# A change to a kernel

A Trainium2 kernel in raw Bass. Each change is traced through the code before it is run; then its result is given, and at the end why.

## The inputs

From the reference program:

~~~python
kernel_name = 'mk_perceiver_d1_seqx_r2_b8b0c0'
~~~

The reference program's inputs, by name, type and shape:

~~~text
x: float32 [32, 32, 512]
ctx_1024: float32 [32, 257, 512]
L0_attn_wq_w: float32 [512, 512]
L0_attn_wq_b: float32 [512]
L0_attn_wk_w: float32 [512, 512]
L0_attn_wk_b: float32 [512]
L0_attn_wv_w: float32 [512, 512]
L0_attn_wv_b: float32 [512]
L0_attn_wo_w: float32 [512, 512]
L0_attn_wo_b: float32 [512]
L0_ffn_wg: float32 [64, 512]
L0_ffn_shared_w1: float32 [3072, 512]
L0_ffn_shared_w2: float32 [512, 1536]
L0_ffn_expert_w1: float32 [64, 3072, 512]
L0_ffn_expert_w2: float32 [64, 512, 1536]
~~~

## The kernel

This version passes the check below. Parts that the changes do not touch are left out, as marked.

~~~python
from contextlib import ExitStack
import concourse.bass as bass
from concourse import mybir
F32 = mybir.dt.float32
F32R = mybir.dt.float32r
BF16 = mybir.dt.bfloat16
I32 = mybir.dt.int32
ALU = mybir.AluOpType
ACT = mybir.ActivationFunctionType
AX = mybir.AxisListType
P = 128
B = 32
SQ = 32
SK = 257
D = 512
G = D // P
DH = 32
T = B * SQ
TT = T // P
# ... lines 20 to 22 left out
J = FFN // P
# ... lines 24 to 26 left out
CW = UP + D
# ... lines 28 to 30 left out
HALF = T // 2
# ... lines 32 to 36 left out
NB = FFN // D
NP = NE * NB
UNIT = G * D
# ... lines 40 to 42 left out
HELD = 5
R = RING + MORE
SLOTS = tuple((LOW + 2 + i) % RING for i in range(RING)) + tuple(range(RING, R))
# ... lines 46 to 53 stand in the diff
    def settle(self):
        self.eng.wait_ge(self.sem, self.n)
    def then(self, ins):
        self.did(ins)
        self.settle()
def tile_stats(dve, X, stats, mv, t, ready, n, stats_done):
    dve.wait_ge(ready, n)
    dve.bn_stats(stats[:, t, :], X[:, t, :]).then_inc(stats_done, 1)
    dve.wait_ge(stats_done, 2 * t + 1)
    dve.bn_aggr(mv[:, t, :], stats[:, t, :]).then_inc(stats_done, 1)
def layernorm_tiles(dve, X, XN, mv, small, xn_ready, first, end):
    for t in range(first, end):
        dve.tensor_scalar(XN[:, t, :], X[:, t, :], mv[:, t, 0:1], small[:, 1, t:t + 1],
                          ALU.subtract, ALU.mult).then_inc(xn_ready, 1)
def variance(dve, mv, small, done, first, end):
    done.then(dve.tensor_scalar(small[:, 0, first:end], mv[:, first:end, 1], EPS, None, ALU.add))
def inverse_std(act, small, ln_done, taken, std_ready, given, first, end):
    var, r = small[:, 0, first:end], small[:, 1, first:end]
    act.wait_ge(ln_done, taken)
    act.activation(r, var, ACT.Ln).then_inc(std_ready, 1)
    act.wait_ge(std_ready, given + 1)
    act.activation(r, r, ACT.Exp, scale=-0.5).then_inc(std_ready, 1)
def refine(dve, small, done, std_ready, given, first, end):
    var, r, a = small[:, 0, first:end], small[:, 1, first:end], small[:, 2, first:end]
    dve.wait_ge(std_ready, given + 2)
    done.then(dve.tensor_tensor(a, r, r, ALU.mult))
    done.then(dve.tensor_tensor(a, a, var, ALU.mult))
    done.then(dve.tensor_scalar(a, a, -0.5, 1.5, ALU.mult, ALU.add))
    done.then(dve.tensor_tensor(r, r, a, ALU.mult))
REFINED = 5
def layernorm(dve, X, XN, mv, small, done, std_ready, xn_ready, first=0, end=TT):
    variance(dve, mv, small, done, 0, TT)
    refine(dve, small, done, std_ready, 0, 0, TT)
    layernorm_tiles(dve, X, XN, mv, small, xn_ready, first, end)
def program(nc, x, ctx_k, ctx_v, ctx_l, wq, wk, wv, wo, bq, bk, bv, bo, wg, shared, experts, out):
    root = ExitStack()
    with root:
        def allocator(stack):
            def sb(name, shape, dt=F32):
                return stack.enter_context(nc.sbuf_tensor(name, shape, dt))
            return sb
        def sem(name):
            return root.enter_context(nc.semaphore(name))
        sb = allocator(root)
        ps = root.enter_context(nc.psum_tensor("ps", [P, 8, 512], F32))
        xn_dram = nc.dram_tensor("xn_scratch", [T, D], F32, kind="Internal").ap()
        X = sb("X", [P, TT, D])
        ident = sb("ident", [P, P])
        stats = sb("stats", [P, TT, 6])
        mv = sb("mv", [P, TT, 2])
        small = sb("small", [P, 3, TT])
# ... lines 105 to 110 left out
        weights = root.enter_context(ExitStack())
        sb = allocator(weights)
        W = sb("W", [P, 4, G, D])
# ... lines 114 to 122 stand in the diff
            PR = sb("a_PR", [P, 3, G, SK + 1])
            PT = sb("a_PT", [P, 2, 2, G, P])
            AT = sb("a_AT", [P, 2, 2 * G, P])
            VL = sb("a_VL", [P, 2, D])
            LK = sb("a_LK", [P, D])
            OT = sb("a_OT", [P, D])
# ... lines 129 to 136 left out
            stats1 = sem("a_stats1")
# ... lines 138 to 140 left out
            ln_done = sem("a_ln_done")
            std_ready = sem("a_std_ready")
            xn_ready = sem("a_xn_ready")
            xt_psum = sem("a_xt_psum")
# ... lines 145 to 151 left out
            spread_done = sem("a_spread_done")
            t_done = sem("a_t_done")
# ... lines 154 to 162 left out
            back_taken = sem("a_back_taken")
            x1_ready = sem("a_x1_ready")
            LV = 3
            def tile_ending(b, lag):
                return (b - lag) // 4 if b >= lag + 3 and (b - lag) % 4 == 3 and (b - lag) // 4 < TT else None
            def sums(t):
                return ps[:, 7, 256 + 32 * (t % 2):288 + 32 * (t % 2)].rearrange("p (c v) -> p c v", v=2)
# ... lines 170 to 176 stand in the diff
                    tiles = slice(PARTS[i], PARTS[i + 1])
                    sp.dma_start(X[:, tiles, :], x_dram[:, tiles, :]).then_inc(x_in[i], 16)
                def keys(b):
# ... lines 180 to 186 left out
                def last_row(b):
                    if b >= 8 and b % 4 == 0:
                        sp.wait_ge(lk_ready, b // 4 - 1)
                    sp.dma_start(VL[SQ * (b % 4):SQ * (b % 4) + SQ, b // 4 % 2, :], ctx_l[b:b + 1, :].to_broadcast([SQ, D])).then_inc(vl_in[b // 4 % 2], 16)
# ... lines 191 to 196 left out
                for b in range(B):
                    if b + 4 < B:
                        keys(b + 4)
# ... lines 200 to 206 stand in the diff
                for i, v in enumerate((bv, bo)):
                    sp.dma_start(bvo[:, i, :], v.to_broadcast([P, D])).then_inc(w_in, 16)
            @block.gpsimd
            def _(pool):
                pool.memset(ident[:, :], 0.0).then_inc(made, 1)
                pool.memset(place[:, :, :, :], 0.0).then_inc(made, 1)
                pool.wait_ge(made, 2)
                pool.affine_select(out=ident[:, :], in_=ident[:, :], compare_op=ALU.not_equal, fill=1.0, base=0,
# ... lines 215 to 222 left out
                def spread(b):
# ... lines 224 to 226 left out
                    pool.tensor_tensor(PL[:, b % 2, :, :, :],
                                       PR[:, b % 3, :, SK - 1:SK + 1].rearrange("p g (o v) -> p g o v", o=1).to_broadcast([P, G, 4, 2]),
                                       place[:, :, :, :], ALU.mult).then_inc(spread_done, 1)
                def add_last(t):
# ... lines 231 to 238 left out
                    pool.tensor_tensor(X[:, t, :], X[:, t, :], LK[:, :], ALU.add).then_inc(last_added, 1)
                pool.wait_ge(made, 2 + 4 * G)
                for b in range(B + 5):
                    if 1 <= b <= B:
# ... lines 243 to 247 left out
            def _(pe):
                def turn_tokens(t):
                    pe.wait_ge(xn_ready, t + 1)
                    if t >= 1:
                        pe.wait_ge(xt_copied, t)
                    if t >= 3:
                        pe.wait_ge(back_taken, 2 * (t - 2))
                    for g in range(G):
                        last = pe.transpose(ps[:, 6, g * P:(g + 1) * P], XN[:, t, g * P:(g + 1) * P], ident[:, :])
                    last.then_inc(xt_psum, 1)
                def scores(b):
# ... lines 259 to 262 left out
                    at = slice(SQ * b, SQ * (b + 1))
                    for g in range(G):
                        if b >= 1:
                            pe.wait_ge(exp_done, 4 * (b - 1) + g + 1)
                        for h in range(4):
                            r = slice(32 * h, 32 * h + 32)
                            c = h ^ g
                            last = pe.matmul(ps[32 * c:32 * c + 32, g, 0:SK], XT[r, g, at], K[r, i, g, :], start=True, stop=True,
# ... lines 271 to 273 left out
                def turn(b):
# ... lines 275 to 277 left out
                    for g in range(G):
                        for k in range(2):
                            last = pe.transpose(ps[:, 4 + k, g * P:(g + 1) * P], PR[:, b % 3, g, k * P:(k + 1) * P], ident[:, :])
                    last.then_inc(t_done, 1)
# ... lines 282 to 293 left out
                def to_tokens(b):
                    t, j = b // 4, b % 4
                    pe.wait_ge(spread_done, b + 1)
# ... lines 297 to 301 left out
                def turn_back(t, half):
                    pe.wait_ge(at_ready, 4 * t + 4)
                    pe.wait_ge(xt_copied, min(t + 3, TT))
                    if 2 * t + half >= 1:
                        pe.wait_ge(back_taken, 2 * t + half)
                    for g in range(G):
                        last = pe.transpose(ps[:, 6, g * P:(g + 1) * P], AT[:, t % 2, 2 * g + (half ^ (g % 2)), :], ident[:, :])
# ... lines 309 to 315 stand in the diff
                        pe.wait_ge(at_ready, min(b - LV, B))
                    weighed = tile_ending(b - 1, 2)
                    if weighed is not None:
                        pe.wait_ge(lw_ready, weighed + 1)
                    if 2 <= b < B + 2:
                        to_tokens(b - 2)
                    if LV <= b < B + LV:
# ... lines 323 to 334 stand in the diff
                    act.wait_ge(xt_psum, t + 1)
                    act.activation(XT[:, :, t * P:(t + 1) * P], ps[:, 6, :].rearrange("p (g n) -> p g n", g=G),
                                   ACT.Copy, scale=SCALE).then_inc(xt_copied, 1)
                def copy_turned(b):
                    act.wait_ge(t_done, b + 1)
                    if b >= 2:
                        act.wait_ge(pv_done, b - 1)
                    act.activation(PT[:, b % 2, :, :, :].rearrange("p k g n -> p (k g n)"),
                                   ps[:, 4:6, :].rearrange("p k n -> p (k n)"), ACT.Copy).then_inc(pt_ready, 1)
                act.add_instruction(mybir.InstLoadActFuncSet(name=nc.get_next_instruction_name(), act_func_set_id=LN_EXP))
                for t in range(2):
# ... lines 346 to 351 stand in the diff
                        copy_tokens(b // 4 + 1)
                    for g in range(G if b < B else 0):
                        act.wait_ge(nm_done, 2 * b + g // 2 + 1)
                        if b >= 3 and g == 0:
                            act.wait_ge(t_done, b - 2)
                            act.wait_ge(spread_done, b - 2)
                        act.activation(PR[:, b % 3, g, 0:SK], ps[:, g, 0:SK], ACT.Exp, bias=nm[:, b % 2, g:g + 1],
                                       accum_out=PR[:, b % 3, g, SK:SK + 1]).then_inc(exp_done, 1)
# ... lines 360 to 365 stand in the diff
                def measure(t):
                    part = max(i for i in range(4) if PARTS[i] <= t)
                    tile_stats(dve, X, stats, mv, t, x_in[part], 16, stats0)
                    dve.wait_ge(stats0, 2 * t + 2)
                    variance(dve, mv, small, done, t, t + 1)
                def normalise(t):
                    layernorm_tiles(dve, X, XN, mv, small, xn_ready, t, t + 1)
                for t in range(2):
                    measure(t)
                    refine(dve, small, done, std_ready, 2 * t, t, t + 1)
                    normalise(t)
                def make_fold():
                    dve.wait_ge(ident_ready, 1)
                    dve.tensor_reduce(fold[:, :], ident[:, :].rearrange("p (c q) -> p q c", c=4), AX.X, ALU.add).then_inc(fold_made, 1)
# ... lines 380 to 386 left out
                def largest(b, half):
                    k, gs = b % 2, slice(2 * half, 2 * half + 2)
# ... lines 389 to 391 left out
                    dve.tensor_reduce(nm[:, k, gs], ps[:, gs, 0:SK], AX.X, ALU.max, negate=True).then_inc(nm_done, 1)
# ... lines 393 to 399 left out
                def take_back(t, half):
# ... lines 401 to 404 left out
                    dve.tensor_tensor(halved(OT[:, :], half), halved(ps[:, 6, :], half),
                                      rs[:, t % 2, :].rearrange("p (c w o) -> p c w o", w=2, o=1)[:, :, half, :].to_broadcast([P, H // 2, DH]),
                                      ALU.mult).then_inc(back_taken, 1)
                def add_attended(t):
                    dve.wait_ge(back_taken, 2 * t + 2)
# ... lines 410 to 415 stand in the diff
                        largest(b, 1)
                    if b == 0:
                        make_fold()
# ... lines 419 to 421 left out
                    if ahead < TT and b % 4 == 2:
                        refine(dve, small, done, std_ready, 2 * ahead, ahead, ahead + 1)
                    if ahead < TT and b % 4 == 3:
                        normalise(ahead)
                    if LV <= b < B + LV:
                        place_out(b - LV)
# ... lines 428 to 430 left out
                    for half in range(2):
                        t = tile_ending(b, LV + 1 + half)
                        if t is not None:
# ... lines 434 to 447 stand in the diff
            mask = sb("b_mask", [1, 1, T], BF16)
            ones = sb("b_ones", [1, P], BF16)
            S = sb("b_S", [P, 2, 4 * G, SQ])
            PT = sb("b_PT", [P, 2, G, 4, P])
            ATh = sb("b_ATh", [P, 2, G, P], F32R)
# ... lines 453 to 473 stand in the diff
            s_done = sem("b_s_done")
            soft = sem("b_soft")
# ... lines 476 to 478 left out
            t_done = sem("b_t_done")
            pt_ready = sem("b_pt_ready")
            pv_done = sem("b_pv_done")
            ath_done = sem("b_ath_done")
            atl_done = sem("b_atl_done")
# ... lines 484 to 532 stand in the diff
                    else:
                        pe.wait_ge(wl_done, 2)
                        pe.wait_ge(k_copied, 8)
# ... lines 536 to 542 stand in the diff
                        pe.wait_ge(ones_made, 1)
                        pe.wait_ge(mask_ready, 2)
                    if t >= 2:
# ... lines 546 to 548 left out
                    for g in range(G):
                        for b in range(4):
                            at = slice(t * P + b * SQ, t * P + (b + 1) * SQ)
                            c = g * P + b * SQ
                            for h in range(4):
                                r = slice(32 * h, 32 * h + 32)
                                last = pe.matmul(ps[r, t % 2, c:c + SQ], QT[r, g, at], KT[r, g, at],
                                                 start=False, stop=(g == 3 and b == 3), skip_group_check=True)
                    last.then_inc(s_done, 1)
                def turn(t):
# ... lines 559 to 561 left out
                    for g in range(G):
                        last = pe.transpose(ps[:, 2, g * P:(g + 1) * P], S[:, t % 2, 4 * g:4 * g + 4, :].rearrange("p b n -> p (b n)"), ident[:, :])
                    last.then_inc(t_done, 1)
                def values(t):
# ... lines 566 to 569 left out
                    for g in range(G):
                        for h in range(4):
                            r = slice(32 * h, 32 * h + 32)
# ... lines 573 to 576 left out
                def project_out(t):
                    pe.wait_ge(atl_done, t + 1)
                    pe.wait_ge(wl_done, 3)
                    if t >= 2:
                        pe.wait_ge(o_added, t - 1)
# ... lines 582 to 598 stand in the diff
                        scores(t)
                    if 1 <= t < TT:
                        turn(t - 1)
# ... lines 602 to 607 left out
            @block.scalar
            def _(act):
                def weights_high(i):
                    if i >= VALUE:
                        act.wait_ge(qk_psum, 12 if i == VALUE else 16)
                    act.activation(pair(i)[0], whole(i), ACT.Copy).then_inc(wh_done, 1)
                def attended_high(t):
                    act.wait_ge(pv_done, t + 1)
# ... lines 616 to 638 stand in the diff
                    if t >= 2:
                        attended_high(t - 2)
                    if 1 <= t <= TT:
                        if t == 1:
                            act.wait_ge(zeroed, 1)
                        act.wait_ge(t_done, t)
                        if t >= 3:
                            act.wait_ge(pv_done, t - 2)
                        for b in range(4):
                            r = slice(SQ * b, SQ * b + SQ)
                            act.activation(PT[r, (t - 1) % 2, :, b, :], ps[r, 2, :].rearrange("p (g n) -> p g n", g=G), ACT.Copy).then_inc(pt_ready, 1)
                    if t < TT:
                        act.wait_ge(sub_done, t + 1)
                        act.activation(S[:, t % 2, :, :], S[:, t % 2, :, :], ACT.Exp, scale=SCALE).then_inc(exp_done, 1)
            @block.vector
# ... lines 654 to 672 stand in the diff
                        n = 8 * half + 4 + o
                        dve.wait_ge(qk_psum, n + 1)
                        dve.tensor_scalar(KT[:, o, half * HALF:half * HALF + HALF], ps[:, 4 + n % 4, :], bqk[:, 1, o:o + 1], None,
                                          ALU.add).then_inc(k_copied, 1)
# ... lines 677 to 679 left out
                def shift(t):
                    dve.wait_ge(s_done, t + 1)
                    scored = ps[:, t % 2, :].rearrange("p (c n) -> p c n", n=SQ)
                    chain.then(dve.tensor_reduce(mx[:, :], scored, AX.X, ALU.max))
                    if t >= 2:
                        dve.wait_ge(t_done, t - 1)
                    dve.tensor_tensor(S[:, t % 2, :, :], scored, bc(mx), ALU.subtract).then_inc(sub_done, 1)
                def normalise(t):
                    dve.wait_ge(exp_done, t + 1)
                    chain.then(dve.tensor_reduce(sm[:, :], S[:, t % 2, :, :], AX.X, ALU.add))
                    chain.then(dve.reciprocal(sm[:, :], sm[:, :]))
                    dve.tensor_tensor(S[:, t % 2, :, :], S[:, t % 2, :, :], bc(sm), ALU.mult).then_inc(pr_ready, 1)
                def take_attended(t):
                    dve.wait_ge(pv_done, t + 1)
                    dve.wait_ge(ath_done, t + 1)
                    dve.tensor_tensor(ATl[:, t % 2, :, :], ps[:, 3, :].rearrange("p (g n) -> p g n", g=G), ATh[:, t % 2, :, :],
                                      ALU.subtract).then_inc(atl_done, 1)
                def add_out(t):
                    dve.wait_ge(x_bias, TT)
# ... lines 699 to 717 stand in the diff
                take_keys(1)
                for t in range(TT + 4):
                    if t >= 4:
# ... lines 721 to 725 left out
                        take_attended(t - 2)
                    if t < TT:
                        normalise(t)
# ... lines 729 to 734 stand in the diff
        XG = sb("XG", [P, 2, D])
        XO = sb("XO", [P, 2, P])
        XSh = sb("XSh", [P, G, T], F32R)
# ... lines 738 to 745 left out
        routing = root.enter_context(ExitStack())
        sb = allocator(routing)
        WS = sb("WS", [P, NE, TT, 6], BF16)
# ... lines 749 to 762 left out
        def early_halves(i):
            rows = slice(2 * i, 2 * i + 2)
            return (XSh[:, rows, :].rearrange("p k n -> p (k n)"), XSl[:, rows, :].rearrange("p k n -> p (k n)"))
        def early_unit(i):
            return ring[:, SLOTS[i] * UNIT:(SLOTS[i] + 1) * UNIT]
# ... lines 768 to 777 left out
        with ExitStack() as st:
# ... lines 779 to 804 left out
            XN = ring[:, PAIR:PAIR + TT * D].rearrange("p (t d) -> p t d", t=TT)
# ... lines 806 to 810 left out
            ln_done = sem("c_ln_done")
            std_ready = sem("c_std_ready")
            xn_ready = sem("c_xn_ready")
            xt_psum = sem("c_xt_psum")
# ... lines 815 to 853 left out
            block = root.enter_context(nc.Block())
# ... lines 855 to 859 left out
            def add_shared(dve, half):
                dve.wait_ge(dn_done, J * half + J)
                for t in range(4):
                    row = 4 * half + t
                    dve.tensor_tensor(X[:, row, :], X[:, row, :], ps[:, 4 + t, :], ALU.add).then_inc(so_added, 1)
# ... lines 865 to 867 left out
            def _(sp):
                def store_rows(half):
                    tiles = slice(4 * half, 4 * half + 4)
                    sp.wait_ge(so_added, 4 * half + 4)
                    sp.dma_start(out_tiles[:, tiles, :], X[:, tiles, :]).then_inc(so_out[half], 16)
                sp.dma_start(wgs, wg).then_inc(wg_in, 16)
                sp.dma_start(raw(0), shared[0]).then_inc(raw_in[0], 16)
                sp.wait_ge(xn_ready, TT)
                sp.dma_start(xn_dram.rearrange("(t p) d -> p t d", p=P), XN).then_inc(scratch_out, 16)
# ... lines 877 to 879 left out
                sp.wait_ge(xt_psum, TT)
# ... lines 881 to 892 left out
                for i in range(RING):
                    at = SLOTS[i]
# ... lines 895 to 898 left out
                    sp.dma_start(ring[:, at * UNIT:(at + 1) * UNIT], source(i)).then_inc(unit_in[i % R], 16)
                sp.wait_ge(zero_out, 32)
            @block.scalar
            def _(act):
                def copy_turned_tile(t):
                    act.wait_ge(xt_psum, t + 1)
                    act.activation(XT[:, :, t * P:(t + 1) * P], ps[:, t % 2, :].rearrange("p (g n) -> p g n", g=G),
                                   ACT.Copy).then_inc(xt_copied, 1)
                def tokens_high(k, half):
                    cols = slice(half * HALF, half * HALF + HALF)
                    act.wait_ge(xt_copied, 4 * half + 4)
                    act.activation(XSh[:, k, cols], XT[:, k, cols], ACT.Copy).then_inc(xs_high, 1)
                def high_up(n):
# ... lines 912 to 914 left out
                    act.activation(UPh[:, n % 2, :], raw(n // 2)[:, n % 2, 0:UP], ACT.Copy).then_inc(uph_done, 1)
# ... lines 916 to 920 left out
                def high_down(n):
# ... lines 922 to 924 left out
                    act.activation(DNh[:, n % 4, :], raw(n // 2)[:, n % 2, UP:CW], ACT.Copy).then_inc(dnh_done, 1)
                def high(n):
                    act.wait_ge(gf_done, n + 1)
                    act.activation(gs(n, 0), GF[:, n % 2, :], ACT.Copy).then_inc(gh_done, 1)
                def copy_rows(g):
                    act.wait_ge(lt_psum, g + 1)
                    act.activation(LT[:, :], ps[:, 3, 0:32], ACT.Copy).then_inc(lt_ready, 1)
                def copy_slots(g):
                    act.wait_ge(lm_psum, g + 1)
                    act.activation(LM[:, :, 4 * g:4 * g + 4, :].rearrange("p w c v -> p w (c v)"),
                                   ps[:, 3, 64:192].rearrange("p (w n) -> p w n", w=2)[:, :, 0:24], ACT.Copy).then_inc(lm_ready, 1)
# ... lines 936 to 954 left out
                for i in range(EARLY):
                    act.wait_ge(unit_in[i], 16)
                    act.activation(early_halves(i)[0], early_unit(i), ACT.Copy).then_inc(hi_done, 1)
            @block.vector
            def _(dve):
                chain = Tally(dve, chain_s)
                bc = lambda v: v.rearrange("p (t o) -> p t o", o=1).to_broadcast([P, TT, NE])
                def tokens_low(k):
                    dve.wait_ge(xs_high, k + 1)
                    dve.tensor_tensor(XSl[:, k, 0:HALF], XT[:, k, 0:HALF], XSh[:, k, 0:HALF], ALU.subtract).then_inc(xs_low, 1)
                def shift_logits():
# ... lines 966 to 968 left out
                    dve.tensor_tensor(L, lg, bc(red[:, 0, :]), ALU.subtract).then_inc(shifted, 1)
# ... lines 970 to 1002 left out
                def weight_part(i):
                    part = WS[:, :, :, 3 + i].rearrange("p e t -> p t e")
                    if i == 2:
                        dve.wait_ge(numbered, 3)
                        dve.tensor_copy(part, L).then_inc(ranked, 1)
# ... lines 1008 to 1031 left out
                def low_up(n):
                    dve.wait_ge(uph_done, n + 1)
                    dve.tensor_tensor(UPl[:, n % 2, :], raw(n // 2)[:, n % 2, 0:UP], UPh[:, n % 2, :], ALU.subtract).then_inc(upl_done, 1)
                def low_down(n):
                    dve.wait_ge(dnh_done, n + 1)
                    dve.tensor_tensor(DNl[:, n % 4, :], raw(n // 2)[:, n % 2, UP:CW], DNh[:, n % 4, :], ALU.subtract).then_inc(dnl_done, 1)
                def low(n):
                    dve.wait_ge(gh_done, n + 1)
                    dve.tensor_tensor(gs(n, 1), GF[:, n % 2, :], gs(n, 0), ALU.subtract).then_inc(gl_done, 1)
# ... lines 1041 to 1085 left out
                for i in range(EARLY):
                    h, l = early_halves(i)
                    dve.wait_ge(hi_done, i + 1)
                    dve.tensor_tensor(l, early_unit(i), h, ALU.subtract).then_inc(lo_done, 1)
            @block.gpsimd
            def _(pool):
                exact = dict(allow_small_or_imprecise_dtypes=True)
                pool.wait_ge(xn_ready, TT)
# ... lines 1094 to 1102 left out
                for k in range(G):
                    pool.wait_ge(xs_high, G + k + 1)
                    pool.tensor_tensor(XSl[:, k, HALF:T], XT[:, k, HALF:T], XSh[:, k, HALF:T], ALU.subtract).then_inc(xs_low2, 1)
# ... lines 1106 to 1119 left out
            def _(pe):
                def turn_tile(t):
                    pe.wait_ge(xn_ready, t + 1)
                    if t >= 2:
                        pe.wait_ge(xt_copied, t - 1)
                    for g in range(G):
                        last = pe.transpose(ps[:, t % 2, g * P:(g + 1) * P], XN[:, t, g * P:(g + 1) * P], ident[:, :])
                    last.then_inc(xt_psum, 1)
# ... lines 1128 to 1149 left out
                def up(n):
                    cols = slice(n // J * HALF, n // J * HALF + HALF)
# ... lines 1152 to 1160 left out
                    for part in range(2):
                        if part == 1 and n >= 1:
                            pe.wait_ge(silu_done, n)
                        for k in range(G):
                            at = slice((part * G + k) * P, (part * G + k + 1) * P)
# ... lines 1166 to 1204 left out
                def first_tokens():
# ... lines 1206 to 1210 left out
                    pe.transpose(first_over_ps, XO[:, 0, :], ident[:, :]).then_inc(xe_psum, 1)
# ... lines 1212 to 1231 left out
        with ExitStack() as st:
# ... lines 1233 to 1248 left out
            def unit(i):
                at = SLOTS[i % R]
# ... lines 1251 to 1255 left out
            def halves(nth):
                at = nth % HELD
# ... lines 1258 to 1260 left out
            t_done = sem("e_t_done")
# ... lines 1262 to 1282 left out
            def _(sp):
                sp.wait_ge(dn_done, 2 * J)
                sp.wait_ge(lo_done, EARLY)
                for i in range(RING, 3 * NP):
                    if i == R:
                        sp.wait_ge(so_added, 8)
                        sp.dma_start(out_tiles[:, 4:8, :], X[:, 4:8, :]).then_inc(so_out[1], 16)
                    if i >= R:
# ... lines 1291 to 1293 left out
                        elif n >= 1:
                            sp.wait_ge(t_done, n)
# ... lines 1296 to 1299 left out
            def _(act):
                def high(kind, n):
# ... lines 1302 to 1307 left out
                    act.activation(halves(nth)[0], unit(i), ACT.Copy).then_inc(hi_done, 1)
# ... lines 1309 to 1315 left out
                def silu_over(n):
                    if n >= 1:
                        act.wait_ge(t_done, n)
# ... lines 1319 to 1323 left out
                def copy_turned(n):
                    act.wait_ge(t_done, n + 1)
                    if n >= 2:
                        act.wait_ge(d_done, n - 1)
                    act.activation(GTh[:, n % 2, :, :], turn_ps.rearrange("p (j n) -> p j n", j=G), ACT.Copy).then_inc(gt_done, 1)
                    act.activation(GTo[:, n % 2, :, :], overturn_ps.rearrange("p (j n) -> p j n", j=G), ACT.Copy).then_inc(gto_done, 1)
                def tokens_high(e):
                    act.wait_ge(xe_psum, e + 1)
                    if e >= 2:
                        act.wait_ge(u_done, NB * (e - 1))
                    act.activation(XEh[:, e % 2, :, :], turned_tokens(e)[0].rearrange("p (k n) -> p k n", k=G), ACT.Copy).then_inc(xeh_done, 1)
                def tokens_over(e):
# ... lines 1336 to 1338 left out
                    act.activation(XEo[:, e % 2, :, :], turned_tokens(e)[1].rearrange("p (k n) -> p k n", k=G), ACT.Copy).then_inc(xeo_done, 1)
                def weigh(e):
# ... lines 1341 to 1345 left out
                    act.activation(Y, down_ps, ACT.Copy, scale=gates[:, e, 0:1]).then_inc(y_ready, 1)
                    act.activation(Y2, overdown_ps, ACT.Copy, scale=gates[:, e, 1:2]).then_inc(y2_ready, 1)
# ... lines 1348 to 1372 left out
            def _(dve):
                def low(kind, n):
                    h, l = halves(NTH[kind, n])
                    dve.wait_ge(hi_done, NTH[kind, n] + 1)
                    dve.tensor_tensor(l, unit(place(kind, n)), h, ALU.subtract).then_inc(lo_done, 1)
                def product(n):
                    dve.wait_ge(silu_done, n + 1)
                    dve.wait_ge(u_done, n + 1)
                    if n >= 2:
                        dve.wait_ge(t_done, n - 1)
                    dve.tensor_tensor(GF[n % 2], SL[n % 2], up_ps, ALU.mult).then_inc(gf_done, 1)
                def product_over(n):
                    dve.wait_ge(slo_done, n + 1)
                    if n >= 1:
                        dve.wait_ge(t_done, n)
                    dve.tensor_tensor(GFo[:, :], SLo[:, :], over_ps[:, P:2 * P], ALU.mult).then_inc(gfo_done, 1)
                def tokens_low(e):
                    dve.wait_ge(xeh_done, e + 1)
                    if e >= 2:
                        dve.wait_ge(u_done, NB * (e - 1))
                    dve.tensor_tensor(XEl[:, e % 2, :, :], turned_tokens(e)[0].rearrange("p (k n) -> p k n", k=G), XEh[:, e % 2, :, :],
                                      ALU.subtract).then_inc(xel_done, 1)
# ... lines 1395 to 1418 left out
            def _(pool):
# ... lines 1420 to 1436 left out
                held = 1
# ... lines 1438 to 1448 left out
            def _(pe):
# ... lines 1450 to 1459 left out
                def project(dst, kind, n, done):
                    e = n // NB
                    high, low = halves(NTH[kind, n])
                    pe.wait_ge(lo_done, NTH[kind, n] + 1)
                    for k in range(G):
                        h, l = XEh[:, e % 2, k, :], XEl[:, e % 2, k, :]
                        wh, wl = high[:, k * D:(k + 1) * D], low[:, k * D:(k + 1) * D]
                        pe.matmul(dst, h, wh, start=(k == 0), stop=False)
                        pe.matmul(dst, h, wl, start=False, stop=False)
                        last = pe.matmul(dst, l, wh, start=False, stop=(k == G - 1))
                    last.then_inc(done, 1)
# ... lines 1471 to 1520 left out
                def down(n):
# ... lines 1522 to 1527 left out
                    for j in range(G):
                        h, l = GTh[:, n % 2, j, :], GTl[:, n % 2, j, :]
                        wh, wl = high[:, j * D:(j + 1) * D], low[:, j * D:(j + 1) * D]
# ... lines 1531 to 1581 left out
        for part in range(2):
# ... lines 1583 to 1615 left out
~~~

## The check

Each version is built for the chip and then run in the instruction-level simulator with its race detector on. The run must end, and the outputs must be finite and agree with the reference within bounds. A version can fail by a data race, a semaphore race, a deadlock, NaN or inf, wrong values, a read of memory that it has not written, or a refusal by the build. The simulator fills memory that was never written with NaN and refuses most reads of bytes that still belong to an earlier tile.

## Change 1, to the kernel above

~~~diff
--- before.py
+++ after.py
@@ -46,8 +46,8 @@
 PAIR = 2 * CW
 NH = CAP // 32
 class Tally:
-    def __init__(self, eng, sem):
-        self.eng, self.sem, self.n = eng, sem, 0
+    def __init__(self, eng, sem, n=0):
+        self.eng, self.sem, self.n = eng, sem, n
     def did(self, ins):
         ins.then_inc(self.sem, 1)
         self.n += 1
@@ -114,9 +114,77 @@
         bqk = sb("bqk", [P, 2, G])
         bvo = sb("bvo", [P, 2, D])
         w_in = sem("w_in")
+        wq_in = sem("wq_in")
+        front = root.enter_context(ExitStack())
+        sb = allocator(front)
+        with ExitStack() as under:
+            XTl = allocator(under)("b_XTl", [P, TT, G, P], F32R)
+        XN = sb("XN", [P, TT, D])
+        XTh = sb("b_XTh", [P, TT, G, P], F32R)
+        WP = sb("b_WP", [P, 4, UNIT], F32R)
+        QUERY, KEY, VALUE, OUT = range(4)
+        whole = lambda i: W[:, i, :, :].rearrange("p k d -> p (k d)")
+        def pair(i):
+            return WP[:, 2 * (i % 2), :], WP[:, 2 * (i % 2) + 1, :]
+        def query_part(v, o):
+            return v.rearrange("p (k d) -> p k d", k=G)[:, :, o * P:(o + 1) * P]
+        bn_done = sem("b_ln_done")
+        bstd_ready = sem("b_std_ready")
+        bxn_ready = sem("b_xn_ready")
+        bxt_psum = sem("b_xt_psum")
+        xth_done = sem("b_xth_done")
+        xtl_done = sem("b_xtl_done")
+        wh_done = sem("b_wh_done")
+        wlq_done = sem("b_wlq_done")
+        wl_done = sem("b_wl_done")
+        qk_psum = sem("b_qk_psum")
+        q_copied = sem("b_q_copied")
+        k_copied = sem("b_k_copied")
+        EARLY_TILES = 4
+        block = front.enter_context(nc.Block())
+        def terms(pe, dst, held, streamed, first, last):
+            (hh, hl), (sh, sl) = held, streamed
+            pe.matmul(dst, hh, sh, start=first, stop=False)
+            pe.matmul(dst, hh, sl, start=False, stop=False)
+            return pe.matmul(dst, hl, sh, start=False, stop=last)
+        def project_part(pe, i, half, o):
+            n = 8 * half + 4 * i + o
+            if i == KEY and half == 0:
+                pe.wait_ge(wl_done, 1)
+            pe.wait_ge(xtl_done, 4 * half + 4)
+            tiles = slice(4 * half, 4 * half + 4)
+            wh, wl = pair(i)
+            if n < 4:
+                pe.wait_ge(wlq_done, o + 1)
+            else:
+                m = n - 4
+                pe.wait_ge(q_copied if m // 4 % 2 == 0 else k_copied, 4 * (m // 8) + m % 4 + 1)
+            for k in range(G):
+                at = slice(k * D + o * P, k * D + (o + 1) * P)
+                last = terms(pe, ps[:, 4 + n % 4, :].rearrange("p (t n) -> p t n", t=4), (wh[:, at], wl[:, at]),
+                             (XTh[:, tiles, k, :], XTl[:, tiles, k, :]), k == 0, k == G - 1)
+            last.then_inc(qk_psum, 1)
+        def turn_early(pe, t):
+            pe.wait_ge(bxn_ready, t + 1)
+            for g in range(G):
+                last = pe.transpose(ps[:, t, g * P:(g + 1) * P], XN[:, t, g * P:(g + 1) * P], ident[:, :])
+            last.then_inc(bxt_psum, 1)
+        def tokens_high(act, t):
+            act.wait_ge(bxt_psum, t + 1)
+            act.activation(XTh[:, t, :, :], ps[:, t % 4, :].rearrange("p (g n) -> p g n", g=G), ACT.Copy).then_inc(xth_done, 1)
+        def tokens_low(dve, t):
+            dve.wait_ge(xth_done, t + 1)
+            dve.tensor_tensor(XTl[:, t, :, :], ps[:, t % 4, :].rearrange("p (g n) -> p g n", g=G), XTh[:, t, :, :],
+                              ALU.subtract).then_inc(xtl_done, 1)
+        def query_weights_high(act, o):
+            act.wait_ge(wq_in, 16)
+            act.activation(query_part(pair(QUERY)[0], o), query_part(whole(QUERY), o), ACT.Copy).then_inc(wh_done, 1)
+        def query_weights_low(dve, o):
+            dve.wait_ge(wh_done, o + 1)
+            dve.tensor_tensor(query_part(pair(QUERY)[1], o), query_part(whole(QUERY), o), query_part(pair(QUERY)[0], o),
+                              ALU.subtract).then_inc(wlq_done, 1)
         with ExitStack() as st:
             sb = allocator(st)
-            XN = sb("a_XN", [P, TT, D])
             XT = sb("a_XT", [P, G, T])
             K = sb("a_K", [P, 4, G, SK])
             V = sb("a_V", [P, 4, 2, D])
@@ -170,7 +238,6 @@
             def halved(v, half):
                 return v.rearrange("p (c w d) -> p c w d", w=2, d=DH)[:, :, half, :]
             PARTS = (0, 1, 2, 4, TT)
-            block = st.enter_context(nc.Block())
             @block.sync
             def _(sp):
                 def tokens(i):
@@ -200,7 +267,9 @@
                     if b >= 4:
                         context(b)
                     last_row(b)
-                for i, w in enumerate((wq, wk, wv, wo)):
+                    if b == B - 8:
+                        sp.dma_start(W[:, QUERY, :, :], wq).then_inc(wq_in, 16)
+                for i, w in ((KEY, wk), (VALUE, wv), (OUT, wo)):
                     sp.dma_start(W[:, i, :, :], w).then_inc(w_in, 16)
                 for i, v in enumerate((bq, bk)):
                     sp.dma_start(bqk[:, i, :], v).then_inc(w_in, 16)
@@ -309,7 +378,7 @@
                     last.then_inc(back_psum, 1)
                 pe.wait_ge(ident_ready, 1)
                 turn_tokens(0)
-                for b in range(B + 6):
+                for b in range(B + LV + 2):
                     if b < B:
                         scores(b)
                     if b > LV:
@@ -323,12 +392,17 @@
                         values(b - LV)
                     if 1 <= b <= B:
                         turn(b - 1)
+                    if b == B:
+                        for t in range(EARLY_TILES):
+                            turn_early(pe, t)
                     if b % 4 == 2 and b // 4 + 1 < TT:
                         turn_tokens(b // 4 + 1)
                     for half in range(2):
                         t = tile_ending(b, LV + 1 + half)
                         if t is not None:
                             turn_back(t, half)
+                    if B + LV <= b < B + LV + 2:
+                        project_part(pe, QUERY, 0, b - B - LV)
             @block.scalar
             def _(act):
                 def copy_tokens(t):
@@ -346,6 +420,8 @@
                     inverse_std(act, small, ln_done, REFINED * t + 1, std_ready, 2 * t, t, t + 1)
                 copy_tokens(0)
                 for b in range(B + 2):
+                    if B - 4 <= b < B:
+                        query_weights_high(act, b - B + 4)
                     if b >= 2:
                         copy_turned(b - 2)
                     if b % 4 == 3 and b // 4 + 1 < TT:
@@ -360,6 +436,10 @@
                     if b % 4 == 1 and b // 4 + 2 < TT:
                         n = b // 4 + 2
                         inverse_std(act, small, ln_done, REFINED * n + 1, std_ready, 2 * n, n, n + 1)
+                    if b == B - 10:
+                        inverse_std(act, small, bn_done, 1, bstd_ready, 0, 0, EARLY_TILES)
+                for t in range(EARLY_TILES):
+                    tokens_high(act, t)
             @block.vector
             def _(dve):
                 done = Tally(dve, ln_done)
@@ -410,6 +490,7 @@
                     dve.wait_ge(last_added, t + 1)
                     dve.tensor_tensor(X[:, t, :], X[:, t, :], OT[:, :], ALU.add).then_inc(x1_ready, 1)
                     tile_stats(dve, X, stats, mv, t, x1_ready, t + 1, stats1)
+                early = Tally(dve, bn_done)
                 for b in range(B + 6):
                     if b < B:
                         largest(b, 0)
@@ -434,14 +515,25 @@
                             take_back(t, half)
                             if half == 1:
                                 add_attended(t)
+                    if b == B - 10:
+                        dve.wait_ge(stats1, 2 * EARLY_TILES)
+                        variance(dve, mv, small, early, 0, EARLY_TILES)
+                    if b == B - 8:
+                        refine(dve, small, early, bstd_ready, 0, 0, EARLY_TILES)
+                    if B - 7 <= b < B - 3:
+                        t = b - B + 7
+                        layernorm_tiles(dve, X, XN, mv, small, bxn_ready, t, t + 1)
+                    if B - 2 <= b < B:
+                        query_weights_low(dve, b - B + 2)
+                    if B < b < B + 3:
+                        for t in range(2 * (b - B) - 2, 2 * (b - B)):
+                            tokens_low(dve, t)
+                    if b == B + 2:
+                        for o in range(2, G):
+                            query_weights_low(dve, o)
                 dve.wait_ge(stats1, 2 * TT)
         with ExitStack() as st:
             sb = allocator(st)
-            with ExitStack() as under:
-                XTl = allocator(under)("b_XTl", [P, TT, G, P], F32R)
-            XN = sb("b_XN", [P, TT, D])
-            XTh = sb("b_XTh", [P, TT, G, P], F32R)
-            WP = sb("b_WP", [P, 4, UNIT], F32R)
             QT = sb("b_QT", [P, G, T])
             KT = sb("b_KT", [P, G, T])
             VV = sb("b_VV", [P, TT, D])
@@ -453,21 +545,9 @@
             ATl = sb("b_ATl", [P, 2, G, P], F32R)
             mx = sb("b_mx", [P, 4 * G])
             sm = sb("b_sm", [P, 4 * G])
-            ln_done = sem("b_ln_done")
-            std_ready = sem("b_std_ready")
-            xn_ready = sem("b_xn_ready")
-            xt_psum = sem("b_xt_psum")
-            xth_done = sem("b_xth_done")
-            xtl_done = sem("b_xtl_done")
-            wh_done = sem("b_wh_done")
-            wl_done = sem("b_wl_done")
-            wlq_done = sem("b_wlq_done")
             ones_made = sem("b_ones_made")
             zeroed = sem("b_zeroed")
             mask_ready = sem("b_mask_ready")
-            qk_psum = sem("b_qk_psum")
-            q_copied = sem("b_q_copied")
-            k_copied = sem("b_k_copied")
             v_psum = sem("b_v_psum")
             v_copied = sem("b_v_copied")
             x_bias = sem("b_x_bias")
@@ -484,49 +564,21 @@
             o_psum = sem("b_o_psum")
             o_added = sem("b_o_added")
             stats2 = sem("b_stats2")
-            QUERY, KEY, VALUE, OUT = range(4)
-            whole = lambda i: W[:, i, :, :].rearrange("p k d -> p (k d)")
-            def pair(i):
-                return WP[:, 2 * (i % 2), :], WP[:, 2 * (i % 2) + 1, :]
-            block = st.enter_context(nc.Block())
             @block.gpsimd
             def _(pool):
+                pool.wait_ge(t_done, B)
                 pool.memset(ones[:, :], 1.0).then_inc(ones_made, 1)
                 pool.wait_ge(q_copied, 1)
                 pool.memset(PT[:, :, :, :, :], 0.0).then_inc(zeroed, 1)
             @block.tensor
             def _(pe):
                 def turn_tile(t):
-                    pe.wait_ge(xn_ready, t + 1)
-                    if t >= 4:
-                        pe.wait_ge(xtl_done, t - 3)
-                        pe.wait_ge(mask_ready, 1)
+                    pe.wait_ge(bxn_ready, t + 1)
+                    pe.wait_ge(xtl_done, t - 3)
+                    pe.wait_ge(mask_ready, 1)
                     for g in range(G):
                         last = pe.transpose(ps[:, t % 4, g * P:(g + 1) * P], XN[:, t, g * P:(g + 1) * P], ident[:, :])
-                    last.then_inc(xt_psum, 1)
-                def terms(dst, held, streamed, first, last):
-                    (hh, hl), (sh, sl) = held, streamed
-                    pe.matmul(dst, hh, sh, start=first, stop=False)
-                    pe.matmul(dst, hh, sl, start=False, stop=False)
-                    return pe.matmul(dst, hl, sh, start=False, stop=last)
-                def project(i, half):
-                    if half == 0 and i == KEY:
-                        pe.wait_ge(wl_done, 1)
-                    pe.wait_ge(xtl_done, 4 * half + 4)
-                    tiles = slice(4 * half, 4 * half + 4)
-                    wh, wl = pair(i)
-                    for o in range(G):
-                        n = 8 * half + 4 * i + o
-                        if n < 4:
-                            pe.wait_ge(wlq_done, o + 1)
-                        else:
-                            m = n - 4
-                            pe.wait_ge(q_copied if m // 4 % 2 == 0 else k_copied, 4 * (m // 8) + m % 4 + 1)
-                        for k in range(G):
-                            at = slice(k * D + o * P, k * D + (o + 1) * P)
-                            last = terms(ps[:, 4 + n % 4, :].rearrange("p (t n) -> p t n", t=4), (wh[:, at], wl[:, at]),
-                                         (XTh[:, tiles, k, :], XTl[:, tiles, k, :]), k == 0, k == G - 1)
-                        last.then_inc(qk_psum, 1)
+                    last.then_inc(bxt_psum, 1)
                 def project_values(t):
                     if t >= 2:
                         pe.wait_ge(v_copied, t - 1)
@@ -536,7 +588,7 @@
                     wh, wl = pair(VALUE)
                     for k in range(G):
                         cols = slice(k * D, (k + 1) * D)
-                        last = terms(ps[:, 4 + t % 2, :], (XTh[:, t, k, :], XTl[:, t, k, :]), (wh[:, cols], wl[:, cols]), k == 0, k == G - 1)
+                        last = terms(pe, ps[:, 4 + t % 2, :], (XTh[:, t, k, :], XTl[:, t, k, :]), (wh[:, cols], wl[:, cols]), k == 0, k == G - 1)
                     last.then_inc(v_psum, 1)
                 def scores(t):
                     if t == 0:
@@ -582,17 +634,17 @@
                     wh, wl = pair(OUT)
                     for k in range(G):
                         cols = slice(k * D, (k + 1) * D)
-                        last = terms(ps[:, 6 + t % 2, :], (ATh[:, t % 2, k, :], ATl[:, t % 2, k, :]), (wh[:, cols], wl[:, cols]),
+                        last = terms(pe, ps[:, 6 + t % 2, :], (ATh[:, t % 2, k, :], ATl[:, t % 2, k, :]), (wh[:, cols], wl[:, cols]),
                                      k == 0, k == G - 1)
                     last.then_inc(o_psum, 1)
-                for t in range(4):
+                pe.wait_ge(back_taken, 2 * TT)
+                for o in range(2, G):
+                    project_part(pe, QUERY, 0, o)
+                for t in range(EARLY_TILES, TT):
                     turn_tile(t)
-                project(QUERY, 0)
-                for t in range(4, TT):
-                    turn_tile(t)
-                project(KEY, 0)
-                project(QUERY, 1)
-                project(KEY, 1)
+                for i, half in ((KEY, 0), (QUERY, 1), (KEY, 1)):
+                    for o in range(G):
+                        project_part(pe, i, half, o)
                 for t in range(TT + 3):
                     if t < TT:
                         project_values(t)
@@ -616,23 +668,22 @@
                     if t >= 2:
                         act.wait_ge(o_psum, t - 1)
                     act.activation(ATh[:, t % 2, :, :], ps[:, 3, :].rearrange("p (g n) -> p g n", g=G), ACT.Copy).then_inc(ath_done, 1)
-                def take_queries(half):
-                    for o in range(G):
-                        n = 8 * half + o
-                        act.wait_ge(qk_psum, n + 1)
-                        act.activation(QT[:, o, half * HALF:half * HALF + HALF], ps[:, 4 + n % 4, :], ACT.Identity,
-                                       bias=bqk[:, 0, o:o + 1]).then_inc(q_copied, 1)
-                inverse_std(act, small, ln_done, 1, std_ready, 0, 0, TT)
-                act.wait_ge(w_in, 16 * 8)
-                weights_high(QUERY)
-                for half in range(2):
-                    for t in range(4 * half, 4 * half + 4):
-                        act.wait_ge(xt_psum, t + 1)
-                        act.activation(XTh[:, t, :, :], ps[:, t % 4, :].rearrange("p (g n) -> p g n", g=G),
-                                       ACT.Copy).then_inc(xth_done, 1)
-                    if half == 0:
-                        weights_high(KEY)
-                    take_queries(half)
+                def take_query(half, o):
+                    n = 8 * half + o
+                    act.wait_ge(qk_psum, n + 1)
+                    act.activation(QT[:, o, half * HALF:half * HALF + HALF], ps[:, 4 + n % 4, :], ACT.Identity,
+                                   bias=bqk[:, 0, o:o + 1]).then_inc(q_copied, 1)
+                act.wait_ge(w_in, 16 * 7)
+                weights_high(KEY)
+                take_query(0, 0)
+                take_query(0, 1)
+                inverse_std(act, small, bn_done, REFINED + 1, bstd_ready, 2, EARLY_TILES, TT)
+                take_query(0, 2)
+                take_query(0, 3)
+                for t in range(EARLY_TILES, TT):
+                    tokens_high(act, t)
+                for o in range(G):
+                    take_query(1, o)
                 weights_high(VALUE)
                 weights_high(OUT)
                 for t in range(TT + 2):
@@ -654,19 +705,11 @@
             def _(dve):
                 chain = Tally(dve, soft)
                 bc = lambda v: v[:, :].rearrange("p (c o) -> p c o", o=1).to_broadcast([P, 4 * G, SQ])
-                def tokens_low(t):
-                    dve.wait_ge(xth_done, t + 1)
-                    dve.tensor_tensor(XTl[:, t, :, :], ps[:, t % 4, :].rearrange("p (g n) -> p g n", g=G), XTh[:, t, :, :],
-                                      ALU.subtract).then_inc(xtl_done, 1)
                 def find_masked(half):
                     dve.tensor_scalar(mask[0:1, 0, half * HALF:half * HALF + HALF].rearrange("p (t n) -> p t n", t=4), ps[0:1, 0:4, 0:P],
                                       0.0, MASKED, ALU.is_equal, ALU.mult).then_inc(mask_ready, 1)
-                def query_weights_low(o):
-                    dve.wait_ge(wh_done, 1)
-                    part = lambda v: v.rearrange("p (k d) -> p k d", k=G)[:, :, o * P:(o + 1) * P]
-                    dve.tensor_tensor(part(pair(QUERY)[1]), part(whole(QUERY)), part(pair(QUERY)[0]), ALU.subtract).then_inc(wlq_done, 1)
                 def weights_low(i):
-                    dve.wait_ge(wh_done, i + 1)
+                    dve.wait_ge(wh_done, G + i)
                     dve.tensor_tensor(pair(i)[1], whole(i), pair(i)[0], ALU.subtract).then_inc(wl_done, 1)
                 def take_keys(half):
                     for o in range(G):
@@ -699,19 +742,17 @@
                     dve.wait_ge(o_psum, t + 1)
                     dve.tensor_tensor(X[:, t, :], X[:, t, :], ps[:, 6 + t % 2, :], ALU.add).then_inc(o_added, 1)
                     tile_stats(dve, X, stats, mv, t, o_added, t + 1, stats2)
-                layernorm(dve, X, XN, mv, small, Tally(dve, ln_done), std_ready, xn_ready, 0, 4)
-                query_weights_low(0)
-                for t in range(4):
-                    tokens_low(t)
+                late = Tally(dve, bn_done, REFINED)
+                variance(dve, mv, small, late, EARLY_TILES, TT)
+                dve.wait_ge(spread_done, B)
                 find_masked(0)
-                layernorm_tiles(dve, X, XN, mv, small, xn_ready, 4, TT)
-                for o in range(1, G):
-                    query_weights_low(o)
                 weights_low(KEY)
+                refine(dve, small, late, bstd_ready, 2, EARLY_TILES, TT)
+                layernorm_tiles(dve, X, XN, mv, small, bxn_ready, EARLY_TILES, TT)
                 for t in range(TT):
                     dve.tensor_tensor(X[:, t, :], X[:, t, :], bvo[:, 1, :], ALU.add).then_inc(x_bias, 1)
-                for t in range(4, TT):
-                    tokens_low(t)
+                for t in range(EARLY_TILES, TT):
+                    tokens_low(dve, t)
                 find_masked(1)
                 take_keys(0)
                 weights_low(VALUE)
@@ -729,6 +770,7 @@
                     if t == 1:
                         weights_low(OUT)
                 dve.wait_ge(stats2, 2 * TT)
+        front.close()
         weights.close()
         sb = allocator(root)
         ring = sb("ring", [P, RING * UNIT])
~~~

### Trace

1. Hunks in order.
- `Tally` takes a start count `n`.
- Stack `front` now holds XN (with XTl laid under it), XTh, WP and one shared `nc.Block()`; the b_ LayerNorm and projection semaphores and the helper functions are now made before phase a. Phase a loses its own XN and its own block.
- SP loads `wq` at b = B-8 on `wq_in`; the other weights stay on `w_in`.
- PE's loop ends at B+LV+2. It gains `turn_early` (banks 0-3) at b = 32 and `project_part` (banks 4, 5) at b = 35, 36.
- ACT gains `query_weights_high` at b = 28..31, an early `inverse_std` at b = 22, and `tokens_high` after the loop.
- DVE gains early variance, refine, normalise, query weights and `tokens_low`.
- Phase b loses its block and the moved semaphores. The Pool part gains `pool.wait_ge(t_done, B)`. PE, ACT and DVE are re-ordered for tiles 4..7.
- `front.close()` comes after phase b.

2. Tally counts. `early` does variance (1) and refine (4 more), ending at bn_done = 5 = REFINED. `late = Tally(dve, bn_done, REFINED)` starts at 5, its variance gives 6, and ACT waits for `REFINED + 1` = 6. On bstd_ready the early Ln and Exp give 2; the late pair waits for 3 and gives 4, which `refine(..., bstd_ready, 2, ...)` asks for. These agree.

3. Early statistics. `tile_ending(b, 5)` gives t = 3 at b = 20, so stats1 has 8 increments due before `dve.wait_ge(stats1, 8)` at b = 22. At b = 22 phase a's refine works on column 7 of `small`, while the early one works on columns 0..3. ACT's early `inverse_std` follows its exps of b = 22, and DVE's variance at b = 22 needs only those and older work. DVE's refine at b = 24 finds bstd_ready = 2 reachable. No cycle here.

4. XN and XTl. Each is 8*512*4 = 16384 bytes at one address, tile t on tile t. Does `tokens_low(0)` at b = 33 overwrite XN[:, 0] before its transpose has read it? It waits `xth_done` 1, ACT waited `bxt_psum` 1, and that increment is on the last transpose of the tile. Closed by `act.wait_ge(bxt_psum, t + 1)`.

5. PSUM. `turn_early` at PE b = 32 comes after `turn(31)`, which reads PR written by the exps of b = 31; the wait inside `turn` is among the lines left out. Banks 4 and 5 are last read by ACT's `copy_turned(31)`. `project_part` waits `xtl_done` 4, which comes after `xth_done` 4, issued by ACT behind that copy in a strict FIFO queue. Banks 6 and 7 for o = 2, 3 come after `pe.wait_ge(back_taken, 2 * TT)`. These are ordered.

6. Progress at the seam. PE at b = 35 issues `turn_back(7, 0)`, then waits xtl_done 4 and wlq_done 1. DVE gives xtl_done 4 at b = 34 and wlq_done 1 at b = 30, without needing PE's b = 35. ACT leaves its loop after `copy_turned(31)` and gives xth_done 1..4. No cycle. The dropped trip b = 37 had only an at_ready wait that was already met.

7. Weight counts. Four query parts give wh_done 1..4 and KEY gives 5, matching `dve.wait_ge(wh_done, G + i)` = 5 for i = 1. w_in gets 3 weights + 2 + 2 loads = 7*16, as `act.wait_ge(w_in, 16 * 7)` asks. The query load has `wq_in` to itself.

8. Space in phase a. X, ident, stats, mv and small take 17248; W 32768; bqk and bvo 4128; XN, XTh and WP 65536; XT 16384; K 16448; V 16384; PR 12384; PT and AT 16384; VL 4096; LK and OT 4096. The sum is 205856 bytes against about 208 KiB = 212992. That leaves about 7,000 for tensors in lines left out, so the total cannot be formed. The printed small ones (place, PL, nm, rs, fold) look like well under 1 KiB.

9. Phase b buffers now reuse phase a's bytes without a barrier. Relative to XT, a's PR lies at 49216..61600, and b's mask at 49152, ones at about 51200, S at about 51456 and PT from about 55552. So `pool.memset(ones[:, :], 1.0)` writes over PR, and some wait must cover PE's reads of PR. The new line is `pool.wait_ge(t_done, B)`, with B = 32. Which semaphore does it name?

10. Phase a binds `t_done = sem("a_t_done")`, incremented once per `turn(b)`, 32 in all. Phase b keeps `t_done = sem("b_t_done")` in its semaphore list, after `soft` and before its `@block.gpsimd`. Both are the one local name of `program`. When phase b's Pool function is traced, the name holds b_t_done. No printed line saves the old handle under another name or as a default argument. If bodies were instead traced at block close, this reading would not change: the last binding is still b_t_done.

11. Can b_t_done reach 32? Its increment is `last.then_inc(t_done, 1)` in phase b's `turn(t)`, for t = 0..TT-1, so at most 8. ACT's use agrees: `act.wait_ge(t_done, t)` for t up to TT = 8. The wait for 32 is therefore unreachable on any schedule.

12. What hangs behind it. Pool never issues `pool.memset(ones...)`, so `ones_made` stays 0. PE's `scores(0)` in phase b has `pe.wait_ge(ones_made, 1)` and stops there. No `turn` follows, so b_t_done stays at 0. `zeroed` is also never raised, which ACT needs at t = 1. DVE's `shift(0)` then waits on s_done.

13. Other names borrowed across phases: `dve.wait_ge(spread_done, B)` and `pe.wait_ge(back_taken, 2 * TT)` use names that no printed phase b line rebinds, and their counts are 32 and 16, as phase a gives. DVE's mask write over the tail of V and over PR comes after pv_done 32 and, through xth_done and bxt_psum, after `turn(31)`. ACT's QT write over XT follows qk_psum, later on PE than all phase a scores. No earlier race appears.

14. Weighing. The space margin is open but probably fits. The seam's data orders that could be traced hold. The Pool wait on the rebound `t_done` is certain on every schedule: it asks 32 of a semaphore that gets at most 8 increments, and those increments depend on the very memset behind the wait. The forecast is a deadlock at the start of phase b's scores.

Verdict before the run: it deadlocks (chance of passing: 4 in 100).

### Result

The version deadlocked.

~~~text
DeadlockException: Deadlock detected!
simulate(): machine quiescent with 20 timeline(s) still parked — deadlock:
  core 0 I-3341: parked on SemWait { wait: SyncWait { sync_type: semaphore, id: 165, ant_name: Some("b_t_done"), wait_mode: sem_ge_imm, wait_value: Some(32), wait_reg: None }, receive_overhead_ns: 35 }
  core 0 I-3590: parked on SemWait { wait: SyncWait { sync_type: semaphore, id: 154, ant_name: Some("b_ones_made"), wait_mode: sem_ge_imm, wait_value: Some(1), wait_reg: None }, receive_overhead_ns: 12 }
  core 0 I-4562: parked on SemWait { wait: SyncWait { sync_type: semaphore, id: 162, ant_name: Some("b_sub_done"), wait_mode: sem_ge_imm, wait_value: Some(1), wait_reg: None }, receive_overhead_ns: 8 }
  core 0 I-4705: parked on SemWait { wait: SyncWait { sync_type: semaphore, id: 160, ant_name: Some("b_s_done"), wait_mode: sem_ge_imm, wait_value: Some(1), wait_reg: None }, receive_overhead_ns: 7 }
[cut]
~~~

## Trying a fix

Steps 9 to 12 already found this fault. The message's `b_t_done` with `wait_value: Some(32)` is the Pool wait, and `b_ones_made` at 1 is PE's wait in `scores(0)`; `b_s_done` and `b_sub_done` park DVE and ACT behind it. The list is cut.

~~~diff
--- before.py
+++ after.py
@@ -546,4 +546,5 @@
             mx = sb("b_mx", [P, 4 * G])
             sm = sb("b_sm", [P, 4 * G])
+            attended_turned = t_done
             ones_made = sem("b_ones_made")
             zeroed = sem("b_zeroed")
@@ -567,5 +568,5 @@
             @block.gpsimd
             def _(pool):
-                pool.wait_ge(t_done, B)
+                pool.wait_ge(attended_turned, B)
                 pool.memset(ones[:, :], 1.0).then_inc(ones_made, 1)
                 pool.wait_ge(q_copied, 1)
~~~

`attended_turned` keeps the handle of `a_t_done` before the name is rebound, so the wait asks 32 of a semaphore that gets 32. It covers the transposes that read PR, and `to_tokens(30)`, earlier on PE, carries `spread_done` 31 for the bytes under `ones`. No count or space total changes. Phase b now runs past `scores(0)`, so a race over reused bytes that the deadlock hid could appear; the printed orders look closed, which makes a pass likely. Chance of passing: 84 in 100.

The patched version passed the check.

The run confirms that the wait is now met and that the reuse of `a_PR` passes the check; the patched version was not run on a chip. The patch cures the fault: `attended_turned` holds the first phase's handle, the count of 32 stays, and the memsets are ordered after the last transpose that reads `a_PR`, the one in `turn(31)`. It gives up no part of the change.

## Why change 1 failed

The deciding rule comes from the code and the message: a local name means its latest binding where the wait is traced. Before the change each phase had its own `nc.Block()`, and that version passed with no wait in front of the `ones` memset; it is inferred that the boundary between the blocks kept the second phase's writes behind the first phase's reads. The debugging page of the Trainium skill lists unsatisfiable semaphore waits as a cause of kernel hangs, so a chip would likely hang too (not run).

The trace in hindsight. The forecast of the trace was right, and steps 10 and 11 decided it. Step 12's chain gives three of the four printed waits, those of Pool, PE and DVE. It does not name the fourth: ACT stops on `b_sub_done`, before it comes to the `zeroed` wait that the step mentions. The recounted sums hold: 205856 bytes in step 8, PR at 49216 to 61600 in step 9, and 7*16 in step 7. Step 5 leans partly on left-out lines, the waits inside `turn`, and step 13 on the body of `place_out`. Since the simulator ran the failing version, the space doubt of step 8 is settled. The patched version settles the seam's order and values for the checker only, and its run showed no second fault.

To carry over. When a wait reaches back to an earlier phase of a kernel, check which semaphore the name is bound to where the wait is traced. Then compare the awaited value with the increments that this semaphore can receive.
